# A change to a kernel

A Trainium2 kernel in raw Bass. Each change is traced through the code before it is run; then its result is given, and at the end why.

## The kernel

This version passes the check below. Parts that the changes do not touch are left out, as marked.

~~~python
from contextlib import ExitStack
import numpy as np
import concourse.bass as bass
from concourse import mybir
F32 = mybir.dt.float32
F32R = mybir.dt.float32r
ACT = mybir.ActivationFunctionType
ALU = mybir.AluOpType
AX = mybir.AxisListType
B, T, D = 32, 56, 160
KEYS, DC = 1500, 96
PAIRS = B // 2
S = 64
NC = 12
KP = KEYS // NC
HF = D // 2
EPS = 1e-5
PIECE = 4 * KP
NPIECE = KEYS // PIECE
NLO = 6
HEADS = (20, 8, 20)
DH = (64, 20, 8)
CROSS_KEYS = (KEYS, KEYS - 4, KEYS)
NCA = 4
FF = 640
def groups(heads):
    return [(h, min(8, heads - h)) for h in range(0, heads, 8)]
class Signal:
    def __init__(self, sem, name, counts, credit):
        self.sem, self.name, self.counts, self.credit = sem, name, counts, credit
        self.seen = {}
    def __call__(self, t, k):
        before = self.credit + PAIRS * sum(self.counts[:t.ph])
        return self.sem, t.it * self.counts[t.ph] + (before + k)
    def end(self, ph):
        return self.sem, self.credit + PAIRS * sum(self.counts[:ph + 1])
class At:
    def __init__(self, ph, it, ahead=False):
        self.ph, self.it, self.ahead = ph, it, ahead
        self.heads = HEADS[ph]
        self.groups = groups(self.heads)
    def __add__(self, n):
        return At(self.ph, self.it + n)
COUNTS = {
# ... lines 45 to 74 left out
    def nothing(t, b=0, last=False):
        return iter(())
    pre = queries = split = context = maxima = normalise = hand = post = nothing
def xattn_stack(nc, a, sel, hmask, hmask32, out):
    es = ExitStack()
    with es:
        def sb(name, shape, dt=F32):
            return es.enter_context(nc.sbuf_tensor(name, shape, dt))
# ... lines 83 to 100 left out
        ctx_hi = sb("ctx_hi", [KP, 2, NC, DC + 1], F32R)
# ... lines 102 to 141 left out
        ps_s = es.enter_context(nc.psum_tensor("ps_s", [128, 2, 512], F32))
        ps_u = es.enter_context(nc.psum_tensor("ps_u", [128, 3, 512], F32))
        ps_c = es.enter_context(nc.psum_tensor("ps_c", [128, 1536], F32))
        sg = {n: Signal(es.enter_context(nc.semaphore(n)), n, c, cr) for n, (c, cr) in COUNTS.items()}
        f_loaded = es.enter_context(nc.semaphore("f_loaded"))
        w_loaded = es.enter_context(nc.semaphore("w_loaded"))
        l_loaded = es.enter_context(nc.semaphore("l_loaded"))
        consts = es.enter_context(nc.semaphore("consts"))
        wt_psum = es.enter_context(nc.semaphore("wt_psum"))
        wt_ready = es.enter_context(nc.semaphore("wt_ready"))
        wp_psum = es.enter_context(nc.semaphore("wp_psum"))
        wp_ready = es.enter_context(nc.semaphore("wp_ready"))
        scratch = nc.dram_tensor("x_between", (PAIRS, 128, D), F32, kind="Internal").ap()
        sums_d = nc.dram_tensor("sums", (1, 20 * T), F32, kind="Internal").ap()
        recs_d = nc.dram_tensor("recs", (1, 20 * T), F32, kind="Internal").ap()
# ... lines 157 to 177 left out
        def C(first, n_rows, bank, lo, n):
            return ps_c[first:first + n_rows, 512 * bank + lo:512 * bank + lo + n]
        def FC(c):
            return C(0, 128, *((2, 128 * c) if c < 4 else (1, 128) if c == 4 else (0, 128 * c - 640) if c < 9
                               else (1, 0)), 128)
        def E(first, n_rows, bank, lo, n):
            if bank == 2:
                return C(first, n_rows, 2, lo, n)
            return ps_u[first:first + n_rows, 1 + bank, lo:lo + n]
        def banks(t):
            return 2 if t.ph == 1 else 3
        def side_banks(t):
            return E if t.ph == 1 and not t.ahead else C
        N_CONSTS = 13
        MAX_TILES = ((9, 125), (4, 112), (9, 125))
# ... lines 193 to 203 left out
        FACTORS = (("L1_xattn_wq2", "L1_xattn_wk2", "L1_xattn_wv2", "L1_xattn_wo2"),
                   ("L2_xattn_Wq", "L2_xattn_Wk", "L2_xattn_Wv", "L2_xattn_Wout"),
                   ("L3_xattn_q2", "L3_xattn_k2", "L3_xattn_v2", "L3_xattn_o2_w"))
        def factor_views(ph):
            n = HEADS[ph] * DH[ph]
            fq = w_area[0:HF, 0:2 * n].rearrange("p (a n) -> p a n", a=2)
            fk = w_area[0:DC, 2 * n:3 * n]
            fv = w_area[0:DC, 3 * n:4 * n]
            fo = wo_stage if ph == 0 else w_area[:, 4 * n:4 * n + HEADS[ph] * D].rearrange("p (h n) -> p h n", n=D)
            fo = fo[0:DH[ph], 0:HEADS[ph], :]
            return fq, fk, fv, fo
        def factorT(ph, h):
            return w_area[0:DH[ph], 5120 + 352 * (h % 4):5120 + 352 * (h % 4) + 352]
        LN = ((("L1_xattn_g1", "L1_xattn_be1"), ("L1_xattn_g2", "L1_xattn_be2"), ("L1_xattn_g3", "L1_xattn_be3")),
# ... lines 218 to 220 left out
        BIAS = (("L0_xattn_b_out", "L1_xattn_bo1", "L1_xattn_bo2", "L1_xattn_b_ff2"),
                ("L2_xattn_b_out",),
                ("L3_xattn_o1_b", "L3_xattn_o2_b", "L3_xattn_ff_b2"))
        FFW = (("L1_xattn_w_ff1", "L1_xattn_b_ff1", "L1_xattn_w_ff2"), (),
               ("L3_xattn_ff_w1", "L3_xattn_ff_b1", "L3_xattn_ff_w2"))
        def halves(ap):
            return ap.rearrange("(a p) n -> p a n", a=2)
        def column(ap, n):
            return ap.rearrange("(a p o) -> p a o", a=n, o=1)
        def first_loads(ph):
            fq, fk, fv, fo = factor_views(ph)
            q, k, v, o = FACTORS[ph]
            return [(fq, halves(a[q])), (fk, a[k]), (fv, a[v]),
                    (fo, a[o].rearrange("(h d) n -> d h n", h=HEADS[ph]))]
# ... lines 235 to 255 left out
        def ff_loads(ph):
            w1, _, w2 = FFW[ph]
            return [(fw1, halves(a[w1])), (fw2, a[w2].rearrange("(c p) n -> p c n", c=5))]
        def late_loads():
            return [(l1_w[i], halves(a[n])) for i, n in enumerate(("L1_xattn_wq1", "L1_xattn_wk1", "L1_xattn_wv1"))]\
                + ff_loads(0)
        FIRST = [len(first_loads(ph)) for ph in range(3)]
        OTHER = [len(other_loads(ph)) for ph in range(3)]
        def factors_loaded(ph):
            return f_loaded, 16 * sum(FIRST[:ph + 1])
        def weights_loaded(ph):
            return w_loaded, 16 * sum(OTHER[:ph + 1])
        def late_loaded():
            return l_loaded, 16 * len(late_loads())
        def products_before(ph):
            return sum(HEADS[:ph])
        now = {"ph": 0, "count": False}
        def got(name, t, k):
            return sg[name](t, k)
        def sig(name):
            if now["count"]:
                sg[name].seen[now["ph"]] = sg[name].seen.get(now["ph"], 0) + 1
            return sg[name].sem, 1
        def per(name, t):
            return sg[name].counts[t.ph]
        PARTS = {
            "pre": ((40, 3, {4: 1, 7: 0.5, 8: 2, 14: 1, 16: 1.5, 18: 1.5, 22: 2, 27: 2, 34: 1, 35: 0.5, 37: 1, 38: 1.5,
                             39: 4, 40: 4.5}), (29, 3.5, {5: 2, 15: 1.5, 22: 0.5, 23: 2}), (20, 2.5, {2: 3, 6: 1.5, 7: 0.5, 11: 0.5, 15: 0.5, 19: 4, 20: 1})),
            "queries": ((6, 1, {}), (3, 3, {}), (6, 1, {})),
# ... lines 285 to 290 left out
        LEAD = {"split": 4}
        CUT = (18, 9, 3)
        LAST_NORM = (38, None, 18)
        POST = 16
        TAIL = 3
        def schedule(eng, side, main):
            def part(name, step, *args, last=None, **kw):
                length, weight, extra = PARTS[name][args[0].ph]
                def position(number):
                    return weight * (number + sum(e for k, e in extra.items() if k <= number))
                if last is not None:
                    kw["last"] = last
                return step(*args, **kw), position, position(length), LEAD.get(name, 0)
            def cut(steps, position, length, lead, last):
                pending = []
                def head():
                    number = next(steps, None)
                    while number is not None and number <= last:
                        yield number
                        number = next(steps, None)
                    pending.append(number)
                def tail():
                    number = pending[0]
                    while number is not None:
                        yield number
                        number = next(steps, None)
                return ((head(), position, position(last), 0),
                        (tail(), lambda n: position(n) - position(last), length - position(last), 0))
            def before(t, pre=None):
                if pre is None:
                    return [part("split", side.split, t), part("context", side.context, t, 1),
                            part("maxima", side.maxima, t, 1)]
                head, norm = [pre], []
                if t.ph != 1:
                    rest, norm = cut(*pre, LAST_NORM[t.ph])
                    head, norm = [rest], [norm]
                return head + [part("context", side.context, t, 0)] + norm + [part("queries", side.queries, t),
                                                                              part("maxima", side.maxima, t, 0)]
            def lane(parts, start=0.0, tail=0):
                slots = 2 * NC * len(groups(HEADS[now["ph"]])) - start - tail
                total = sum(length for _, _, length, _ in parts)
                pads, before_it = [], 0
                for _, _, length, lead in parts:
                    pads.append(max(0, (lead - start) * total - slots * before_it) / (slots + start - lead))
                    before_it += length
                scale = slots / max(1, total + sum(pads))
                placed = []
                for (f, position, length, _), pad in zip(parts, pads):
                    start += scale * pad
                    placed.append((f, position, start))
                    start += scale * length
                starts = [p[2] for p in placed] + [start]
                def positions():
                    for f, position, at in placed:
                        for number in f:
                            yield at + scale * position(number)
                return positions(), starts
            def apart(steps):
                return steps, []
            def weave(steps, *lanes):
                lanes = [positions for positions, _ in lanes]
                due = [next(x, None) for x in lanes]
                def advance(until=None):
                    while True:
                        ahead = [(at, k) for k, at in enumerate(due) if at is not None]
                        if not ahead or (until is not None and min(ahead)[0] > until):
                            return
                        k = min(ahead)[1]
                        due[k] = next(lanes[k], None)
                for n in steps:
                    if n:
                        advance(n)
                advance()
            def pair(t, first=False, last=False):
                norm = [] if first else [apart(side.normalise(t + (-1), 1))]
                parts = before(t)
                end = [] if first else [part("post", side.post, t + (-1))]
                end += [part("hand", side.hand, t)]
                if not last:
                    pre_a, pre_b = cut(*part("pre", side.pre, t + 1), CUT[t.ph])
                    end += [pre_a]
                if t.ph == 1:
                    weave(main(t, 0, first=first), lane(parts), lane(end, POST), *norm)
                else:
                    weave(main(t, 0, first=first), lane(parts + end), *norm)
                parts, start, tail = [], 0.0, 0
                if not last:
                    parts, tail = before(t + 1, pre_b), TAIL
                elif t.ph < 2:
                    parts, start = [part("pre", side.pre, At(t.ph + 1, 0, ahead=True))], POST + 4.0
                weave(main(t, 1, last=last), lane(parts, start, tail), apart(side.normalise(t, 0)))
            for ph in range(3):
                now.update(ph=ph)
                side.prologue(ph)
                t = At(ph, 0)
                if ph:
                    begin = [part("context", side.context, t, 0), part("queries", side.queries, t),
                             part("maxima", side.maxima, t, 0)]
                else:
                    begin = before(t, part("pre", side.pre, t, first=True))
                weave(iter(()), lane(begin))
                pair(t, first=True)
                for i in range(1, PAIRS - 1):
                    now.update(count=(i == 1))
                    pair(At(ph, i))
                now.update(count=False)
                pair(At(ph, PAIRS - 1), last=True)
                t = At(ph, PAIRS - 1)
                weave(iter(()), apart(side.normalise(t, 1)))
                weave(iter(()), lane([part("post", side.post, t, last=True)]))
        block = es.enter_context(nc.Block())
        @block.sync
        def _(sp):
            cr = a["ctx_768"].rearrange("(i b) (p c) d -> i b p (c d)", b=2, c=NC)
            cx = a["ctx_768"].rearrange("(i b) k d -> i b k d", b=2)
            xv = a["x"].rearrange("(i b) t d -> i b t d", b=2)
            ov = out.rearrange("(i b) t d -> i b t d", b=2)
            def one(ap):
                return ap.rearrange("o p n -> (o p) n")
            def load_weights(ph):
                for dst, src in first_loads(ph):
                    sp.dma_start(dst, src).then_inc(f_loaded, 16)
                with nc.allow_non_contiguous_dma(reason="gains and biases as columns, 640 B to 5 KB once a phase"):
                    for dst, src in other_loads(ph):
                        sp.dma_start(dst, src).then_inc(w_loaded, 16)
            def load_x(t):
                i = bass.ds(t.it, 1)
                sp.wait_ge(*got("x_taken", t, 0))
                if t.ph < 2:
# ... lines 420 to 433 left out
            def load_context(t, b):
                sp.wait_ge(*got("ctx_lo", t, NLO * b))
                sp.wait_ge(*got("ct_psum", t, 3 * b))
                sp.dma_start(ctx_raw[:, :], one(cr[bass.ds(t.it, 1), b, :, :])).then_inc(sg["cr_loaded"].sem, 16)
            def save_x(t):
                sp.wait_ge(*got("xp_ready", t, per("xp_ready", t)))
                i = bass.ds(t.it, 1)
                if t.ph < 2:
                    sp.dma_start(one(scratch[i, :, :]), x_out[:, :]).then_inc(sg["x_saved"].sem, 16)
                else:
                    for b in range(2):
                        sp.dma_start(one(ov[i, b, :, :]), x_out[S * b:S * b + T, :])\
                            .then_inc(sg["x_saved"].sem, 16)
            def normalise(t, b, last=False):
                tiles, n = t.heads // 2, T * t.heads
                tall = "o (p k) -> (o p) k"
                sp.wait_ge(*got("u_copied", t, len(t.groups) * (b + 1)))
                sp.dma_start(sums_d[0:1, 0:n].rearrange("o (h s) -> o h s", s=T), uT[DC:DC + 1, 0:t.heads, b, 0:T])\
                    .then_inc(sg["su_saved"].sem, 16)
                sp.wait_ge(*got("su_saved", t, 16 * (b + 1)))
                sp.dma_start(srec[:, 0:tiles], sums_d[0:1, 0:n].rearrange(tall, k=tiles))\
                    .then_inc(sg["su_loaded"].sem, 16)
                sp.wait_ge(*got("rec_ready", t, b + 1))
                sp.dma_start(recs_d[0:1, 0:n].rearrange(tall, k=tiles), srec[:, 0:tiles])\
                    .then_inc(sg["rc_saved"].sem, 16)
                if t.ph == 0 and b == 0:
                    sp.wait_ge(*got("rp_psum", t, 0))
                    if not last:
                        sp.wait_ge(*got("o_psum", t + 1, 1))
                elif t.ph == 0:
                    sp.wait_ge(*(got("xm_ready", At(1, 0), 1) if last else got("o_psum", t + 1, 2)))
                sp.wait_ge(*got("rc_saved", t, 16 * (b + 1)))
                sp.dma_start(rb[t.ph], recs_d[0:1, 0:n].broadcast_to([DC, n])).then_inc(sg["rb_loaded"].sem, 16)
            def load_next(ph):
                sp.wait_ge(*sg["xm_ready"].end(ph))
                load_weights(ph + 1)
                sp.wait_ge(*got("x_saved", At(ph, 1), 0))
                load_x(At(ph + 1, 0))
                load_context(At(ph + 1, 0), 0)
            for ph in range(3):
                def pair(t, first=False, last=False):
                    load_context(t, 1)
                    if not last:
                        load_x(t + 1)
                    if not first:
                        normalise(t + (-1), 1)
                    if not last:
                        load_context(t + 1, 0)
                    elif t.ph < 2:
                        load_next(t.ph)
                    if not first:
# ... lines 485 to 506 left out
        def _(pe):
            mm, tr = nc.tensor.matmul, nc.tensor.transpose
            def both(dst, lhsT, rhs, first=True, last=True):
                for i in range(2):
                    z = mm(dst, lhsT(i), rhs(i), start=(first and i == 0), stop=(last and i == 1))
                return z
            class side(Idle):
                @staticmethod
                def prologue(ph):
                    if ph == 0:
                        pe.sem_inc(sg["ct_psum"].sem, 1)
                        pe.sem_inc(sg["pv_done"].sem, 36)
                        pe.sem_inc(sg["rp_psum"].sem, 1)
                        pe.wait_ge(consts, N_CONSTS)
                    else:
                        pe.wait_ge(*sg["xp_ready"].end(ph - 1))
                    pe.wait_ge(*factors_loaded(ph))
                    fq, fk, fv, fo = factor_views(ph)
                    dh, n0 = DH[ph], products_before(ph)
                    def product(h):
                        f = factorT(ph, h)
                        pe.wait_ge(wt_ready, n0 + h + 1)
                        if n0 + h >= 2:
                            pe.wait_ge(wp_ready, n0 + h - 1)
                        for i in range(2):
                            mm(ps_u[0:HF, 1 + h % 2, DC * i:DC * i + DC], f[:, HF * i:HF * i + HF], f[:, 160:256],
                               start=True, stop=True)
                        mm(ps_u[0:DC, 1 + h % 2, 192:352], f[:, 256:352], fo[:, h, :],
                           start=True, stop=True).then_inc(wp_psum, 1)
                    for h in range(HEADS[ph]):
                        if n0 + h >= 2:
                            pe.wait_ge(wt_ready, n0 + h - 1)
                        for i in range(2):
                            tr(C(0, dh, h % 2, HF * i, HF), fq[:, i, dh * h:dh * h + dh], ident[0:HF, 0:HF])
                        tr(C(0, dh, h % 2, 160, DC), fk[:, dh * h:dh * h + dh], ident[0:DC, 0:DC])
                        tr(C(0, dh, h % 2, 256, DC), fv[:, dh * h:dh * h + dh], ident[0:DC, 0:DC])\
                            .then_inc(wt_psum, 1)
                        if h:
                            product(h - 1)
                    product(HEADS[ph] - 1)
                    pe.wait_ge(wp_ready, products_before(ph + 1))
                    pe.wait_ge(*weights_loaded(ph))
                @staticmethod
                def inputs(t):
                    pe.wait_ge(*got("cs_loaded", t, 96))
                    tr(side_banks(t)(0, DC, 0, 0, 128), cs[:, :], ident[:, :])
                    pe.wait_ge(*got("x_taken", t, 1))
                    for i in range(2):
                        z = tr(side_banks(t)(0, HF, 1, 128 * i, 128), x_mid[:, HF * i:HF * i + HF], ident[:, :])
                    z.then_inc(*sig("in_psum"))
                @staticmethod
                def norm(t, n, bank):
                    if n and not t.ahead:
                        pe.wait_ge(*got("ctl_ready", t, bank + 1))
                    pe.wait_ge(*got("xn_ready", t, n + 1))
                    for i in range(2):
                        z = tr(C(0, HF, bank, 128 * i, 128), xn[:, HF * i:HF * i + HF], ident[:, :])
                    z.then_inc(*sig("xn_psum"))
                @staticmethod
                def probs_T(t, n, tiles, bank):
                    pe.wait_ge(*got("p_ready" if t.ph == 0 else "s_exp", t, n + 1))
                    for k in range(tiles):
                        z = tr(side_banks(t)(0, 128, bank, 128 * k, 128), sm[:, 128 * k:128 * k + 128], ident[:, :])
                    z.then_inc(*sig("pt_psum"))
                @staticmethod
                def out_slots(t, n, tiles, vb, d, bank):
                    pe.wait_ge(*got("pt_ready", t, n + 1))
                    for b in range(2):
                        for k in range(tiles):
                            z = mm(side_banks(t)(S * b, S, bank, 2 * d * k, 2 * d), pT3[:, k, S * b:S * b + S],
                                   vb[:, b, 2 * k:2 * k + 2, :], start=True, stop=True)
                    z.then_inc(*sig("o_psum"))
                @staticmethod
                def out_T(t, n, m, bank):
                    pe.wait_ge(*got("o_ready", t, n + 1))
                    for i in range(2):
                        z = tr(side_banks(t)(0, HF, bank, 128 * i, 128), oz[:, HF * i:HF * i + HF], ident[:, :])
                    z.then_inc(*sig("ot_psum"))
                @staticmethod
                def project(t, m, w, bias, bank):
                    pe.wait_ge(*got("ot_ready", t, m + 1))
                    r = side_banks(t)(0, 128, bank, 0, D)
                    mm(r, ones[DC:DC + 1, :], rows[t.ph][:, D * bias:D * bias + D], start=True, stop=False)
                    both(r, lambda i: xT[:, i, :, :], lambda i: w[:, i, :], first=False).then_inc(*sig("rm_psum"))
                @staticmethod
                def resume(t):
                    pe.wait_ge(*got("ut_ready", t, -1))
                @staticmethod
                def pre(t, first=False):
                    yield 1
                    if t.ahead:
# ... lines 598 to 600 left out
                    elif not first:
                        if t.ph != 1:
                            pe.wait_ge(*got("mr_ready", t, 0))
                        pe.wait_ge(*got("xp_ready", t, -per("xp_ready", t)))
                    if t.ph == 0:
                        yield from side.pre_0(t)
# ... lines 607 to 771 left out
                def pre_2(t):
                    yield 2
                    side.norm(t, 0, 0)
                    yield 4
                    pe.wait_ge(*got("ht_ready", t, 1))
# ... lines 777 to 800 left out
                    side.out_T(t, 0, 0, 1)
                    yield 17
                    side.project(t, 0, l3_o, 0, 2)
                    yield 19
                    side.norm(t, 1, 0)
                @staticmethod
                def queries(t):
                    for g in range(t.heads // 4):
                        yield 1 + g
                        if g == 0:
                            pe.wait_ge(*got("ctl_ready", t, NPIECE))
                            if t.ph != 1:
                                pe.wait_ge(*got("ht_ready", t, 2))
                        if g >= banks(t):
                            pe.wait_ge(*got("ql_ready", t, g - banks(t) + 1))
                        for h in range(4):
                            w = DC * (4 * g + h)
                            z = both(C(0, DC, g % banks(t), 128 * h, 128), lambda i: w_m[:, i, w:w + DC],
                                     lambda i: hT[:, i, :, :])
                        z.then_inc(*sig("qt_psum"))
                @staticmethod
                def context(t, b):
                    for r in range(NPIECE):
                        yield 1 + r
                        if r == 0:
                            pe.wait_ge(*got("cr_loaded", t, 16 * (b + 1)))
                            if b == 0:
                                pe.wait_ge(*got("xm_ready", t, per("xm_ready", t)))
                                if t.ph == 1:
                                    pe.wait_ge(*got("mr_ready", t, 0))
                                if t.ph == 2 and isinstance(t.it, int) and t.it == 0:
                                    pe.wait_ge(*got("ht_ready", t, 2))
                        if r >= banks(t):
                            pe.wait_ge(*got("ctl_ready", t, NPIECE * b + r - banks(t) + 1))
                        for j in range(4):
                            c = 4 * r + j
                            z = tr(C(0, DC, r % banks(t), KP * j, KP), ctx_raw[:, DC * c:DC * c + DC], ident[0:KP, 0:KP])
                        z.then_inc(*sig("ct_psum"))
                @staticmethod
                def maxima(t, b):
                    tiles, wide = MAX_TILES[t.ph]
                    for k in range(tiles):
                        for r in range(NPIECE):
                            n = NPIECE * k + r
                            yield 1 + n
                            if n == 0:
                                pe.wait_ge(*got("ql_ready", t, per("ql_ready" if b else "qs_ready", t)))
                            if n < NPIECE:
                                last = max(x for x in range(NPIECE) if x % banks(t) == n % banks(t))
                                pe.wait_ge(*got("ctl_ready", t, NPIECE * b + max(n, last) + 1))
                            if n >= banks(t):
                                pe.wait_ge(*got("mp_ready", t, NPIECE * tiles * b + n - banks(t) + 1))
                            mm(C(0, wide, n % banks(t), 0, PIECE), q_hi[0:DC, b, wide * k:wide * k + wide],
                               ctxT_hi[0:DC, b, PIECE * r:PIECE * r + PIECE], start=True, stop=True)\
                                .then_inc(*sig("mp_psum"))
# ... lines 856 to 860 left out
                def post(t, last=False):
                    yield 1
                    pe.wait_ge(*got("ut_ready", t, 2))
                    if not last and t.ph != 1:
                        pe.wait_ge(*got("mr_ready", t, 4))
                    r = side_banks(t)(0, 128, 0, 0, D)
                    if t.ph != 1:
                        mm(r, ones[DC:DC + 1, :], rows[t.ph][:, D * (2 - t.ph // 2):D * (3 - t.ph // 2)], start=True, stop=False)
                    for h in range(t.heads):
                        z = mm(r, uT[0:DC, h, :, :], w_n[:, h, :], start=(t.ph == 1 and h == 0), stop=(h == t.heads - 1))
                    z.then_inc(*sig("rp_psum"))
                    if t.ph == 1:
# ... lines 873 to 891 left out
            def main(t, b, first=False, last=False):
                G = t.groups
                total = NC * len(G)
                before = total * b
                rows_ = DC + MAX_TILES[t.ph][0]
                def scores(n):
                    c, g = divmod(n, len(G))
                    h0, nh = G[g]
                    kp = KP if c < 8 or t.ph != 1 else KP - 1
                    q = slice(T * h0, T * (h0 + nh))
                    k = slice(KP * c, KP * c + kp)
                    dst = ps_s[0:kp, (before + n) % 2, 0:T * nh]
                    pe.wait_ge(*got("exp_done", t, before + n - 1))
                    mm(dst, ctxT_hi[0:rows_, b, k], q_hi[0:rows_, b, q], start=True, stop=False)
                    mm(dst, ctxT_hi[0:DC, b, k], q_lo[:, b, q], start=False, stop=False)
                    mm(dst, ctxT_lo[:, b, k], q_hi[0:DC, b, q], start=False, stop=True).then_inc(*sig("sc_psum"))
                def outputs(n):
                    c, g = divmod(n % total, len(G))
                    cb = b if n >= 0 else 1 - b
                    kp = KP if c < 8 or t.ph != 1 else KP - 1
                    w, s = T * G[g][1], (before + n) % 3
                    pe.wait_ge(*got("pl_ready", t, before + n + 1))
                    if c == 0:
                        pe.wait_ge(*got("u_copied", t, len(G) * (b - 1) + g + 1))
                    dst = ps_u[0:DC + 1, g, 0:w]
                    mm(dst, ctx_hi[0:kp, cb, c, :], p_hi[0:kp, s, 0:w], start=(c == 0), stop=False)
                    mm(ps_u[0:DC, g, 0:w], ctx_lo[0:kp, cb, c, :], p_hi[0:kp, s, 0:w], start=False, stop=False)
                    mm(dst, ctx_hi[0:kp, cb, c, :], p_lo[0:kp, s, 0:w],
                       start=False, stop=(c == NC - 1)).then_inc(*sig("pv_done"))
                for n in range(total + 2 if last else total):
                    yield 2 * n
                    if n == 0:
                        pe.wait_ge(*got("mr_ready", t, b + 1))
                        pe.wait_ge(*got("ctx_lo", t, NLO * (b + 1)))
                    if n < total:
                        scores(n)
                    yield 2 * n + 1
                    if n >= 2 or not first:
                        outputs(n - 2)
            schedule(pe, side, main)
        @block.vector
        def _(dve):
            V = nc.vector
            class side(Idle):
                @staticmethod
                def prologue(ph):
                    if ph == 0:
                        for s, n in (("x_taken", 1), ("cst_ready", 1), ("ut_ready", 2), ("x_handed", 1),
                                     ("xp_ready", 1)):
                            dve.sem_inc(sg[s].sem, n)
                        V.memset(ctxT_hi[DC:DC + 9, :, :].bitcast(F32), 1.0).then_inc(consts, 1)
                        V.memset(q_hi[0:DC, :, 20 * T:].bitcast(F32), 0.0).then_inc(consts, 1)
                    dh, n0 = DH[ph], products_before(ph)
                    for h in range(HEADS[ph]):
                        dve.wait_ge(wt_psum, n0 + h + 1)
                        if n0 + h >= 4:
                            dve.wait_ge(wp_psum, n0 + h - 3)
                        V.tensor_copy(factorT(ph, h), C(0, dh, h % 2, 0, 352)).then_inc(wt_ready, 1)
                    dve.wait_ge(*weights_loaded(ph))
                    dve.wait_ge(consts, N_CONSTS + (ph == 2))
                @staticmethod
                def take(t):
                    dve.wait_ge(*got("x_loaded", t, per("x_loaded", t)))
                    dve.wait_ge(*got("x_handed", t, 0))
                    V.tensor_copy(x_mid[:, :], x_in[:, :]).then_inc(*sig("x_taken"))
                @staticmethod
                def add(t, n, bank):
                    dve.wait_ge(*got("rm_psum", t, n + 1))
                    V.tensor_tensor(x_mid[:, :], x_mid[:, :], side_banks(t)(0, 128, bank, 0, D), ALU.add)\
                        .then_inc(*sig("xm_ready"))
                @staticmethod
                def norm(t, n):
                    if n == 0 and t.ph == 2:
                        dve.wait_ge(*got("x_taken", t, 1))
                    else:
                        dve.wait_ge(*got("xm_ready", t, n + (t.ph == 0)))
                    V.bn_stats(stats[:, :], x_mid[:, :]).then_inc(*sig("ln_stats"))
                    dve.wait_ge(*got("ln_stats", t, n + 1))
                    V.tensor_copy(count[:, :], stats[:, 0:1])
                    V.bn_aggr(mv[:, :], stats[:, :]).then_inc(*sig("ln_mean"))
                    dve.wait_ge(*got("ln_rstd", t, n + 1))
                    V.tensor_scalar(xn[:, :], x_mid[:, :], mv[:, 0:1], rstd[:, :], ALU.subtract, ALU.mult)\
                        .then_inc(*sig("xn_ready"))
# ... lines 975 to 998 left out
                def weigh(t, n, bank):
                    dve.wait_ge(*got("o_psum", t, n + 1))
                    dve.wait_ge(*got("s_rec", t, n + 1))
                    each = [128, t.heads, D // t.heads]
                    V.tensor_tensor(oz[:, :].rearrange("p (h d) -> p h d", h=t.heads),
                                    side_banks(t)(0, 128, bank, 0, D).rearrange("p (h d) -> p h d", h=t.heads),
                                    ssum[:, 0:t.heads].unsqueeze(2).broadcast_to(each), ALU.mult).then_inc(*sig("o_ready"))
                @staticmethod
                def v_blocks(t, vb, bank):
                    for par in range(2):
                        r = slice(S * par, S * par + S)
                        z = V.tensor_copy(vb[r, :, par::2, :], side_banks(t)(S * par, S, bank, 0, 160)
                                          .rearrange("p (b h d) -> p b h d", b=2, h=vb.shape[2] // 2))
                    z.then_inc(*sig("vb_ready"))
                @staticmethod
                def pre(t, first=False):
                    if t.ahead:
                        yield 1
                        dve.wait_ge(consts, N_CONSTS + (t.ph == 2))
                    if t.ph == 0:
                        yield from side.pre_0(t)
                    elif t.ph == 1:
                        yield from side.pre_1(t)
                    else:
                        yield from side.pre_2(t)
                @staticmethod
                def pre_0(t):
# ... lines 1026 to 1073 left out
                    side.add(t, 1, 0)
                    side.norm(t, 1)
                @staticmethod
                def pre_1(t):
# ... lines 1078 to 1123 left out
                def pre_2(t):
                    yield 1
                    side.take(t)
                    side.norm(t, 0)
                    yield 5
                    dve.wait_ge(*got("qkv_psum", t, 1))
# ... lines 1130 to 1142 left out
                    yield 14
                    side.weigh(t, 0, 0)
                    yield 18
                    side.add(t, 0, 2)
                    side.norm(t, 1)
                @staticmethod
                def queries(t):
                    for g in range(t.heads // 4):
                        yield 2 + g
                        dve.wait_ge(*got("qh_ready", t, g + 1))
                        q = slice(4 * T * g, 4 * T * (g + 1))
                        V.tensor_tensor(q_lo[:, 0, q].rearrange("p (h s) -> p h s", h=4),
                                        C(0, DC, g % banks(t), 0, 512).rearrange("p (h b s) -> p h b s", h=4, b=2)[:, :, 0, 0:T],
                                        q_hi[0:DC, 0, q].bitcast(F32).rearrange("p (h s) -> p h s", h=4),
                                        ALU.subtract).then_inc(*sig("ql_ready"))
                @staticmethod
                def split(t):
                    for g, (h0, n) in enumerate(t.groups):
                        yield 2 + g
                        dve.wait_ge(*got("qh_ready", t, per("qs_ready", t) + g + 1))
                        q = slice(T * h0, T * (h0 + n))
                        V.tensor_tensor(q_lo[:, 1, q], q_stage[:, q], q_hi[0:DC, 1, q].bitcast(F32), ALU.subtract)\
                            .then_inc(*sig("ql_ready"))
                @staticmethod
                def context(t, b):
                    yield 1
                    dve.wait_ge(*got("cr_loaded", t, 16 * (b + 1)))
                    V.tensor_copy(ctx_hi[:, b, :, 0:DC], ctx_raw[:, :].rearrange("p (c d) -> p c d", c=NC))\
                        .then_inc(*sig("ctx_hi"))
                    for r in range(NPIECE):
                        yield 2 + r
                        dve.wait_ge(*got("cth_ready", t, NPIECE * b + r + 1))
                        k = slice(PIECE * r, PIECE * r + PIECE)
                        V.tensor_tensor(ctxT_lo[:, b, k], C(0, DC, r % banks(t), 0, PIECE), ctxT_hi[0:DC, b, k].bitcast(F32),
                                        ALU.subtract).then_inc(*sig("ctl_ready"))
                @staticmethod
                def maxima(t, b):
                    tiles, wide = MAX_TILES[t.ph]
                    for k in range(tiles):
                        for r in range(NPIECE):
                            n = NPIECE * k + r
                            yield 2 + n
                            dve.wait_ge(*got("mp_psum", t, NPIECE * tiles * b + n + 1))
                            if t.ph == 1 and r == NPIECE - 1:
                                z = V.tensor_reduce(mpiece[0:wide, k, r:r + 1], C(0, wide, n % banks(t), 0, PIECE)
                                                    .rearrange("p (c s) -> p c s", c=4)[:, :, 0:KP - 1], AX.XY, ALU.max)
                            else:
                                z = V.tensor_reduce(mpiece[0:wide, k, r:r + 1], C(0, wide, n % banks(t), 0, PIECE),
                                                    AX.X, ALU.max)
                            z.then_inc(*sig("mp_ready"))
                    yield 3 * tiles + 2
                    dve.wait_ge(*got("mp_ready", t, NPIECE * tiles * (b + 1)))
                    V.tensor_reduce(mneg[0:wide, 0:tiles], mpiece[0:wide, 0:tiles, :], AX.X, ALU.max, negate=True)\
                        .then_inc(*sig("mx_ready"))
                    yield 3 * tiles + 4
# ... lines 1198 to 1203 left out
                @staticmethod
                def normalise(t, b):
                    tiles = t.heads // 2
                    yield 10
                    dve.wait_ge(*got("su_loaded", t, 16 * (b + 1)))
                    V.reciprocal(srec[:, 0:tiles], srec[:, 0:tiles]).then_inc(*sig("rec_ready"))
                    for g, (h0, n) in enumerate(t.groups):
                        yield POST - 1 + g
                        if g == 0:
                            dve.wait_ge(*got("rb_loaded", t, 16 * (b + 1)))
                        u = uT[0:DC, h0:h0 + n, b, 0:T]
                        z = V.tensor_tensor(u, u, rb[t.ph][:, T * h0:T * (h0 + n)].rearrange("p (h s) -> p h s", h=n),
                                            ALU.mult)
                    z.then_inc(*sig("ut_ready"))
                @staticmethod
                def hand(t):
                    yield 1
                    dve.wait_ge(*got("xp_ready", t, 0))
                    dve.wait_ge(*got("xm_ready", t, per("xm_ready", t)))
                    V.tensor_copy(x_post[:, :], x_mid[:, :]).then_inc(*sig("x_handed"))
                @staticmethod
                def add_post(t, n):
                    dve.wait_ge(*got("rp_psum", t, n + 1))
                    if n == 0:
                        dve.wait_ge(*got("x_handed", t, 1))
                    final = n + 1 == per("xp_ready", t)
                    if final:
                        dve.wait_ge(*got("x_saved", t, 0))
                    V.tensor_tensor((x_out if final else x_post)[:, :], x_post[:, :], side_banks(t)(0, 128, 0, 0, D), ALU.add)\
                        .then_inc(*sig("xp_ready"))
                @staticmethod
                def post(t, last=False):
# ... lines 1236 to 1255 left out
                    side.add_post(t, 1)
            def main(t, b, first=False, last=False):
                return iter(())
            schedule(dve, side, main)
        @block.gpsimd
        def _(pool):
            P = nc.gpsimd
# ... lines 1263 to 1269 left out
            def rsqrt(t, n, mean, var, out_, names):
                m, v, r = names
                pool.wait_ge(*got(m, t, n + 1))
                P.tensor_tensor(var[:, :], mean[:, 1:2], eps[:, :], ALU.add).then_inc(*sig(v))
                pool.wait_ge(*got(v, t, n + 1))
                P.tensor_tensor(out_[:, :], var[:, :], neghalf[:, :], ALU.pow).then_inc(*sig(r))
            class side(Idle):
                @staticmethod
                def prologue(ph):
                    if ph == 0:
                        pool.sem_inc(sg["ctx_lo"].sem, 1)
                        pool.sem_inc(sg["pl_ready"].sem, 2)
                @staticmethod
                def pre(t, first=False):
                    names = ("ln_mean", "ln_var", "ln_rstd")
                    if t.ph == 0:
# ... lines 1286 to 1289 left out
                    if t.ph == 2:
                        yield 1
                        if t.ahead:
                            pool.wait_ge(*sg["xm_ready"].end(1))
                            P.memset(vb_s[:, :], 0.0).then_inc(consts, 1)
                        rsqrt(t, 0, mv, ve, rstd, names)
# ... lines 1296 to 1298 left out
                def maxima(t, b):
                    n = NC // NLO
                    for j in range(NLO):
                        yield 1 + (1 if t.ph == 1 else 2) * j
                        if j == 0:
                            pool.wait_ge(*got("ctx_hi", t, b + 1))
                        P.tensor_tensor(ctx_lo[:, b, n * j:n * j + n, :],
                                        ctx_raw[:, n * DC * j:n * DC * (j + 1)].rearrange("p (c d) -> p c d", c=n),
                                        ctx_hi[:, b, n * j:n * j + n, 0:DC].bitcast(F32), ALU.subtract)\
                            .then_inc(*sig("ctx_lo"))
                @staticmethod
                def post(t, last=False):
                    if t.ph != 1:
                        yield 2
                        rsqrt(t, 0, mvF, veF, rstdF, ("lnf_mean", "lnf_var", "lnf_rstd"))
            def main(t, b, first=False, last=False):
                G = t.groups
                for n in range(NC * len(G)):
                    yield 2 * n + 2
                    c, g = divmod(n, len(G))
                    kp = KP if c < 8 or t.ph != 1 else KP - 1
                    w, k = T * G[g][1], NC * len(G) * b + n
                    pool.wait_ge(*got("exp_done", t, k + 1))
                    pool.wait_ge(*got("pv_done", t, k - 2))
                    P.tensor_tensor(p_lo[0:kp, k % 3, 0:w], p32[0:kp, k % 2, 0:w],
                                    p_hi[0:kp, k % 3, 0:w].bitcast(F32), ALU.subtract).then_inc(*sig("pl_ready"))
            schedule(pool, side, main)
        @block.scalar
        def _(act):
            A = nc.scalar.activation
            SHORT_SCALE = ((20 ** -0.5, 64 ** -0.5), (20 ** -0.5, 20 ** -0.5), (8 ** -0.5,))
            class side(Idle):
                @staticmethod
                def prologue(ph):
                    if ph == 0:
                        act.sem_inc(sg["exp_done"].sem, 2)
                        act.sem_inc(sg["u_copied"].sem, 3)
                    n0 = products_before(ph)
                    for h in range(HEADS[ph]):
                        act.wait_ge(wp_psum, n0 + h + 1)
                        A(w_m[:, :, DC * h:DC * h + DC],
                          ps_u[0:HF, 1 + h % 2, 0:2 * DC].rearrange("p (a n) -> p a n", a=2), ACT.Copy)
                        A(w_n[:, h, :], ps_u[0:DC, 1 + h % 2, 192:352], ACT.Copy).then_inc(wp_ready, 1)
                    act.wait_ge(*weights_loaded(ph))
                @staticmethod
                def norm(t, n, bank):
                    act.wait_ge(*got("xn_psum", t, n + 1))
                    for i in range(2):
                        z = A(hT[:, i, :, :], C(0, HF, bank, 128 * i, 128).rearrange("p (b s) -> p b s", b=2),
                              ACT.Identity, scale=gb[:, i, 2 * n:2 * n + 1], bias=gb[:, i, 2 * n + 1:2 * n + 2])
                    z.then_inc(*sig("ht_ready"))
                @staticmethod
                def exps(t, n, p):
                    act.wait_ge(*got("s_sub", t, n + 1))
                    A(p, p, ACT.Exp, scale=SHORT_SCALE[t.ph][n]).then_inc(*sig("s_exp"))
                @staticmethod
                def pre(t, first=False):
                    two = "p (a b s) -> p a b s"
                    if t.ahead:
# ... lines 1358 to 1449 left out
                def queries(t):
                    for g in range(t.heads // 4):
                        yield 1 + g
                        if g == 0:
                            act.wait_ge(*got("pv_done", t, -(per("pv_done", t) // 2)))
                        act.wait_ge(*got("qt_psum", t, g + 1))
                        q = slice(4 * T * g, 4 * T * (g + 1))
                        src = C(0, DC, g % banks(t), 0, 512).rearrange("p (h b s) -> p h b s", h=4, b=2)[:, :, :, 0:T]
                        A(q_stage[:, q].rearrange("p (h s) -> p h s", h=4), src[:, :, 1, :], ACT.Copy)\
                            .then_inc(*sig("qs_ready"))
                        A(q_hi[0:DC, 0, q].rearrange("p (h s) -> p h s", h=4), src[:, :, 0, :], ACT.Copy)\
                            .then_inc(*sig("qh_ready"))
                @staticmethod
                def split(t):
                    for g, (h0, n) in enumerate(t.groups):
                        yield 1 + g
                        if g == 0:
                            act.wait_ge(*got("sc_psum", t, 0))
                            act.wait_ge(*got("qs_ready", t, per("qs_ready", t)))
                        q = slice(T * h0, T * (h0 + n))
                        A(q_hi[0:DC, 1, q], q_stage[:, q], ACT.Copy).then_inc(*sig("qh_ready"))
                @staticmethod
                def context(t, b):
                    for r in range(NPIECE):
                        yield 1 + r
                        act.wait_ge(*got("ct_psum", t, NPIECE * b + r + 1))
                        A(ctxT_hi[0:DC, b, PIECE * r:PIECE * r + PIECE], C(0, DC, r % banks(t), 0, PIECE), ACT.Copy)\
                            .then_inc(*sig("cth_ready"))
# ... lines 1478 to 1493 left out
            def main(t, b, first=False, last=False):
                G = t.groups
                total = NC * len(G)
                def copy_out(b, some):
                    for g in some:
                        h0, nh = G[g]
                        if g == 0:
                            act.wait_ge(*got("rp_psum", t, 0 if b >= 0 else -per("rp_psum", t)))
                        act.wait_ge(*got("pv_done", t, total * b + total - len(G) + g + 1))
                        A(uT[:, h0:h0 + nh, b % 2, 0:T], ps_u[0:DC + 1, g, 0:T * nh].rearrange("p (h s) -> p h s", h=nh),
                          ACT.Copy).then_inc(*sig("u_copied"))
                for n in range(total):
                    yield 2 * n + 1
                    c, g = divmod(n, len(G))
                    kp = KP if c < 8 or t.ph != 1 else KP - 1
                    w, k = T * G[g][1], total * b + n
                    act.wait_ge(*got("sc_psum", t, k + 1))
                    act.wait_ge(*got("pl_ready", t, k - 1))
                    A(p32[0:kp, k % 2, 0:w], ps_s[0:kp, k % 2, 0:w], ACT.Exp, scale=DH[t.ph] ** -0.5)
                    act.wait_ge(*got("pv_done", t, k - 2))
                    A(p_hi[0:kp, k % 3, 0:w], ps_s[0:kp, k % 2, 0:w], ACT.Exp, scale=DH[t.ph] ** -0.5)\
                        .then_inc(*sig("exp_done"))
                    if n < 2 and not first:
                        yield 2 * n + 2
                        copy_out(b - 1, range(len(G) - 1, len(G)) if n else range(len(G) - 1))
                if last:
                    yield 2 * total + 2
                    copy_out(b, range(len(G)))
# ... lines 1522 to 1530 left out
def kernel(**inputs):
# ... lines 1532 to 1535 left out
    def give(name, v):
        v = np.ascontiguousarray(v)
        arrays[f"in_{name}"] = v
        return nc.dram_tensor(f"in_{name}", v.shape, mybir.dt.from_np(v.dtype), kind="ExternalInput").ap()
# ... lines 1540 to 1548 left out
    out = nc.dram_tensor("out", (B, T, D), F32, kind="ExternalOutput").ap()
# ... lines 1550 to 1553 left out
~~~

## The check

Each version is built for the chip and then run in the instruction-level simulator with its race detector on. The run must end, and the outputs must be finite and agree with the reference within bounds. A version can fail by a data race, a semaphore race, a deadlock, NaN or inf, wrong values, a read of memory that it has not written, or a refusal by the build. The simulator fills memory that was never written with NaN and refuses most reads of bytes that still belong to an earlier tile. The race detector takes semaphore waits and drains, with what follows from them, as order. Queue order serves between TensorE's matmuls and transposes, except in the row-tile case below; on another engine it does not order a compute instruction's write after an earlier compute instruction's read, whatever the distance. It also counts as data races, when nothing orders them, two engines on one PSUM bank and 32-partition quadrant, reads included; two matmuls from different row tiles of one tiling mode into one bank and quadrant; and two Pool instructions in which different Q7 cores both read or both write the same 16 partitions, the cores being counted from each operand's start partition. A wait on an engine's compute instruction covers its earlier compute instructions. Most reads of SBUF or PSUM bytes last written under another tensor's name are refused, padding included.

## Change 1, to the kernel above

~~~diff
--- before.py
+++ after.py
@@ -320,7 +320,7 @@
                 if pre is None:
                     return [part("split", side.split, t), part("context", side.context, t, 1),
                             part("maxima", side.maxima, t, 1)]
-                head, norm = [pre], []
+                head, norm = [pre] if pre else [], []
                 if t.ph != 1:
                     rest, norm = cut(*pre, LAST_NORM[t.ph])
                     head, norm = [rest], [norm]
@@ -373,12 +373,14 @@
                     weave(main(t, 0, first=first), lane(parts), lane(end, POST), *norm)
                 else:
                     weave(main(t, 0, first=first), lane(parts + end), *norm)
-                parts, start, tail = [], 0.0, 0
-                if not last:
-                    parts, tail = before(t + 1, pre_b), TAIL
+                lanes = []
+                if not last and t.ph == 1:
+                    lanes = [lane(before(t + 1, ()), 0.0, TAIL), lane([pre_b], 0.0, TAIL)]
+                elif not last:
+                    lanes = [lane(before(t + 1, pre_b), 0.0, TAIL)]
                 elif t.ph < 2:
-                    parts, start = [part("pre", side.pre, At(t.ph + 1, 0, ahead=True))], POST + 4.0
-                weave(main(t, 1, last=last), lane(parts, start, tail), apart(side.normalise(t, 0)))
+                    lanes = [lane([part("pre", side.pre, At(t.ph + 1, 0, ahead=True))], POST + 4.0)]
+                weave(main(t, 1, last=last), *lanes, apart(side.normalise(t, 0)))
             for ph in range(3):
                 now.update(ph=ph)
                 side.prologue(ph)
@@ -825,7 +827,8 @@
                         if r == 0:
                             pe.wait_ge(*got("cr_loaded", t, 16 * (b + 1)))
                             if b == 0:
-                                pe.wait_ge(*got("xm_ready", t, per("xm_ready", t)))
+                                if t.ph != 1 or t.it == 0:
+                                    pe.wait_ge(*got("xm_ready", t, per("xm_ready", t)))
                                 if t.ph == 1:
                                     pe.wait_ge(*got("mr_ready", t, 0))
                                 if t.ph == 2 and isinstance(t.it, int) and t.it == 0:
~~~

### Trace

**Step 1. The hunks.**
- `before`: an empty `pre` gives an empty `head`; schedule only.
- `pair`, second half: for phase 1, not last, one lane (pre tail, context, queries, maxima) becomes two parallel lanes, `before(t + 1, ())` and `[pre_b]`. This touches the emission order on PE, DVE, Pool and ACT: `ctx_hi`, `ctxT_hi`, `q_hi`, `hT`, PSUM banks of `ps_c` and `ps_u`.
- PE `context`, `b == 0`: the wait on `xm_ready` at `per` remains only for `t.ph != 1 or t.it == 0`.

**Step 2. Does the Python run?** `before(t + 1, ())` passes the `pre is None` test, gets `head = []`, and skips `cut(*pre, ...)` because `t.ph` is 1. Phases 0 and 2 still pass four-element tuples, which are truthy. `pre_b` is bound whenever `not last`. For the last pair of phase 2, `lanes` is empty and `weave` gets only the `apart` lane. `t.it` is a Python int in `schedule`, so `t.it == 0` is a build-time test. This closes.

**Step 3. Do the lanes share a PSUM bank?** In phase 1, `banks(t)` is 2, so context, queries and maxima use `ps_c` banks 0 and 1. `side_banks` gives `E` when not ahead: `ps_u` banks 1 and 2, and `ps_c` bank 2. `groups(8)` has one group, so main outputs hold only `ps_u` bank 0. Printed helpers using `side_banks` therefore stay apart from context. The ahead case uses `C`, but belongs to `it == 0`, where the old wait stays. `pre_1` is left out, so any direct use of `C` there is undecided.

**Step 4. Is `C` bank 0 free of the previous maxima?** PE `context` still waits on `mr_ready` at `(t, 0)`, and PE `main(t, 1)` waits on `mr_ready` at `b + 1`. These follow the maxima chain of the preceding half. The part of that chain after `mx_ready` is left out, but the kept wait is unchanged. Nothing adverse is shown here.

**Step 5. Is `ctxT_hi[:, 0]` safe to overwrite?** ACT writes it after `ct_psum`. PE issues those transposes after all `scores` of `main(t, 0)`, the last reads of `ctxT_hi` half 0. The check lets a wait on an engine's compute instruction cover its earlier compute ones, and the Trainium skill's TensorE page has matmuls completing in program order. This closes.

**Step 6. Who reads `ctx_hi[:, 0]`, and how late?** In phase 1, `total = 12`. In `main(t, 1)` with `first` false, `outputs(n - 2)` starts at n = 0:
- n = 0, after `yield 1`: `outputs(-2)`; `divmod(-2 % 12, 1)` gives c = 10, and `cb = 1 - b = 0`. It reads `ctx_hi[0:124, 0, 10, :]` twice.
- n = 1, after `yield 3`: `outputs(-1)`, c = 11, again half 0.
- n = 2, after `yield 5`: `outputs(0)`, c = 0, half 1.

So pair t's last two reads of half 0 lie in the second half-pair, after PE lane items placed up to 1 and 3 respectively.

**Step 7. Who overwrites half 0?** DVE `context(t + 1, 0)` does, at its first step:
`dve.wait_ge(*got("cr_loaded", t, 16 * (b + 1)))`, then `V.tensor_copy(ctx_hi[:, b, :, 0:DC], ...)`. It writes all 12 chunks, including 10 and 11. Its only explicit wait is `cr_loaded`.

**Step 8. Does `cr_loaded` carry the order?** SP issues that load after `got("ctx_lo", t + 1, 0)` and `got("ct_psum", t + 1, 0)`. These mean pair t's Pool subtractions and PE context transposes, the last of them from the first half of pair t and all emitted before `main(t, 1)`. Pool's main waits in that half use `got("pv_done", t, k - 2)`; at k = 11 this covers nine outputs, indices 0 to 8. SP's preceding `normalise(t - 1, 1)` concerns pair t - 1. None waits for outputs 10 and 11 of pair t.

**Step 9. Does DVE's own queue carry the order?** In the old lane, `pre_b` stood entirely before context. Its later DVE steps wait on PE results such as `rm_psum` in `add`, emitted after the two late outputs, and so covered them.

In the new form the context lane begins at 0.0 with 24 - 3 = 21 slots. The context step is number 1, at `scale * weight`. Context weight and length are in a left-out line. Queries take 3 · 3 = 9 units; maxima has 12 pieces plus closing steps, and context at least four numbers. For the first step to fall beyond 3 of 21 slots, context alone would have to fill well over half the lane. An early position, near 1, is expected.

The `pre_b` lane has length 3.5 · (20 + 1.5 + 0.5 + 2) = 84, so its scale is 0.25 and number 10 sits at 0.875. A DVE pre step there can wait at most on PE items at comparable positions. PE items at or below 3 precede `outputs(-1)`. Such waits do not cover it.

`normalise(t, 0)`, which follows `u_copied` and hence `pv_done`, starts only at 10. First-half DVE waits refer to PE work before `main(t, 1)`. No printed order remains between `outputs(-1)` and the copy.

**Step 10. Does the first half have the same gap, implying a hidden guard?** There `context(t, 1)` overwrites half 1 while `outputs(-2)` and `outputs(-1)` of `main(t, 0)` still read it. But `before(t)` puts `split` first with `LEAD = {"split": 4}`. ACT's `copy_out` follows `yield 4` at n = 1 and waits for the preceding half's final `pv_done`; ACT's split follows it and signals `qh_ready`; DVE's split waits on that before context. The order there comes from the lane arrangement. The new second-half lane has neither split nor lead before context.

**Step 11. Remaining places.** Pool writes `ctx_lo[:, 0]` in `maxima`, late in the lane; by n = 2 its main has waited for `pv_done` through index 11, so a late position is covered. `queries` reads `hT` in phase 1 without an `ht_ready` wait. Whether `pre_1` writes `hT` in the head or tail is left out, so this is undecided. For the printed parts, schedule positions show no cyclic wait.

**Step 12. Forecast.** The expected first fault is in phase 1, first pair: DVE's copy into `ctx_hi[:, 0]` for pair 1 against PE's `outputs(-1)`, probably also `outputs(-2)`, reading chunks 11 and 10 for pair 0. It is a write after read across engines with no covering wait, independent of whether actual timing corrupts values. The left-out context weight and `pre_1` leave some doubt. A data race is forecast.

Verdict before the run: it fails with a data race (chance of passing: 14 in 100).

### Result

The version failed with a data race.

~~~text
RaceCondition: Single-core race (core 0)
WRITE(ctx_hi) without proper synchronization with prior op READ(ctx_hi) which is PE instruction #12594, but this WRITE is only synchronized with PE instructions through #12584.
Prior Instruction I-18548 :  PE Matmult out=[dt.float32@ps_u_set:[[1536, 97], [1, 448]]] in=[dt.float32r@p_lo_set+448:[[1344, 124], [1, 448]], dt.float32r@ctx_hi_set+970:[[2328, 124], [1, 97]]] start_tensor_calc=False stop_tensor_calc=False tile_size=(128, 128) tile_position=(0, 0)  update:S[pv_done]++1
Current Instruction I-43027 : DVE TensorCopy wait:S[cr_loaded]>=560 out=[dt.float32r@ctx_hi_set:[[2328, 125], [97, 12], [1, 96]]] in=[dt.float32@ctx_raw_set:[[1152, 125], [1, 1152]]]  update:S[ctx_hi]++1
~~~

## Trying a fix

Steps 6 to 9 found this: `cr_loaded` 560 = 512 + 32 + 16 is phase 1, pair 1, half 0, on the DVE write; the PE read, #12594 against #12584, has offset 970 = 97 · 10, so it is `outputs(-2)`, chunk 10.

~~~diff
--- before.py
+++ after.py
@@ -376,5 +376,7 @@
                 lanes = []
                 if not last and t.ph == 1:
-                    lanes = [lane(before(t + 1, ()), 0.0, TAIL), lane([pre_b], 0.0, TAIL)]
+                    early, late = cut(*part("context", side.context, t + 1, 0), 2)
+                    rest = [pre_b, late, part("queries", side.queries, t + 1), part("maxima", side.maxima, t + 1, 0)]
+                    lanes = [lane([early], 4.0, 18), lane(rest, 0.0, TAIL)]
                 elif not last:
                     lanes = [lane(before(t + 1, pre_b), 0.0, TAIL)]
@@ -1171,4 +1173,6 @@
                     yield 1
                     dve.wait_ge(*got("cr_loaded", t, 16 * (b + 1)))
+                    if t.ph == 1 and b == 0:
+                        dve.wait_ge(*got("pv_done", t, -(per("pv_done", t) // 2)))
                     V.tensor_copy(ctx_hi[:, b, :, 0:DC], ctx_raw[:, :].rearrange("p (c d) -> p c d", c=NC))\
                         .then_inc(*sig("ctx_hi"))
~~~

The `pv_done` wait counts `outputs(-1)`. Starting context after slot 4 keeps PE steps before that output from depending on DVE work behind the wait. Context steps 1 and 2 stay parallel to `pre_b`; the rest, then `queries`, follow it, so `ctl_ready` again covers ACT's likely late `hT` writes. The left-out weights could still misplace the halves, and `pre_1` could use `ps_c` banks 0 or 1. That risk is moderate. Chance of passing: 66 in 100.

The patched version passed the check.

The run confirms the two edits together, neither alone, and not on a chip. The DVE wait on `pv_done` supplies the missing order, so the fault is cured. The placement adds more order: the context steps after number 2 (one piece on PE and ACT, two on DVE), `queries` and `maxima` again follow `pre_b`, giving up that part of the parallel lane. That move guesses at `hT` writes in the left-out `pre_1`; the run does not show it necessary. No other printed place needs mending.

## Why change 1 failed

The deciding rule is that a write on one engine, after a read of the same bytes on another, needs semaphore order, direct or through other waits: the Trainium skill's overview has engines synchronize only through semaphores and calls unsynchronized access to the same memory a hazard. In the passing kernel, `pre_b` stood before context in one lane, and its DVE waits on later PE results likely supplied the order; part of `pre_1` is left out. A chip is exposed too: pair 0's chunks could be multiplied from pair 1's context (not run).

The trace in hindsight. The forecast was right. Steps 6 to 9 decided it, and they hold. Recounted: 21 slots, `pre_b` length 84, scale 0.25, position 0.875 for number 10, and Pool's wait at k = 11 covering nine outputs.

Step 12 put `outputs(-1)` first and `outputs(-2)` as probable; the message names the latter. Step 6's closing "last two reads" are two outputs, each with two matmuls that read `ctx_hi`. Step 9 guessed an early context position without the left-out weight; the failure supports that. Steps 3, 4 and 11 left doubts about omitted lines, which the message does not settle. The patched version moves `queries` back behind `pre_b`, so its pass does not settle step 11's doubt about `hT` in the changed order either.

To carry over. When parts of one interleaved lane are split into parallel lanes, list the buffers whose reuse was ordered only by an earlier part's waits. Check what the overwriting engine has waited for, directly or through other engines, against the pipeline's delayed last readers, here two outputs carried into the next half-pair.
